# A change to a kernel

A Trainium2 kernel in Tile for eight cores. Each change is traced through the code before it is run; then its result is given, and at the end why.

## The inputs

From the reference program:

~~~python
kernel_name = 'mk_cond_seq_d2_seqx_r4_c2bbf0'
~~~

The reference program's inputs, by name, type and shape, before any split over the cores:

~~~text
x: bfloat16 [4, 512, 256]
cond_256: bfloat16 [4, 64]
L0_cond_Wd: bfloat16 [128, 256]
L0_cond_bd: bfloat16 [128]
L0_cond_Wu: bfloat16 [256, 128]
L0_cond_bu: bfloat16 [256]
L0_cond_Wdd: bfloat16 [32768, 64]
L0_cond_bdd: bfloat16 [32768]
L0_cond_Wdu: bfloat16 [32768, 64]
L0_cond_bdu: bfloat16 [32768]
L1_cond_attn_gamma_w: bfloat16 [256, 64]
L1_cond_attn_beta_w: bfloat16 [256, 64]
L1_cond_W_q: bfloat16 [256, 256]
L1_cond_W_k: bfloat16 [256, 256]
L1_cond_W_v: bfloat16 [256, 256]
L1_cond_W_o: bfloat16 [256, 256]
L1_cond_attn_alpha_w: bfloat16 [256, 64]
L1_cond_ffn_gamma_w: bfloat16 [256, 64]
L1_cond_ffn_beta_w: bfloat16 [256, 64]
L1_cond_gate_w: bfloat16 [1024, 256]
L1_cond_hidden_w: bfloat16 [1024, 256]
L1_cond_out_w: bfloat16 [256, 1024]
L1_cond_out_b: bfloat16 [256]
L1_cond_ffn_alpha_w: bfloat16 [256, 64]
~~~

## The kernel

This version passes the check below. Parts that the changes do not touch are left out, as marked.

~~~python
from contextlib import ExitStack
import concourse.bass as bass
from concourse import mybir
AF = mybir.ActivationFunctionType
ALU = mybir.AluOpType
AX = mybir.AxisListType
F32 = mybir.dt.float32
FR = mybir.dt.float32r
BF = mybir.dt.bfloat16
ALL8 = ("core_a", "core_b", "hbm")
P = 128
def input_shard_spec():
# ... lines 13 to 18 left out
        "L0_cond_Wd": (ALL8, None),
        "L0_cond_Wu": (ALL8, None),
    }
def kernel(tc, ins, outs):
    nc = tc.nc
    with ExitStack() as ctx:
        ctx.enter_context(nc.allow_low_precision(reason="bf16 operands, fp32 accumulation"))
        ctx.enter_context(nc.allow_non_contiguous_dma(reason="small strided loads"))
        sb = ctx.enter_context(tc.sbuf_pool(name="sb", bufs=1))
        ps = ctx.enter_context(tc.psum_pool(name="ps", bufs=1))
        def S2(shape, dt, name):
            return ps.tile(shape, dt, name=name, tag="st", bufs=2)
        def B1(shape, dt, name):
            return ps.tile(shape, dt, name=name, tag="x", bufs=3)
        oa = ps.tile([P, 512], F32, name="oa")
        rcvd = sb.tile([P, 8, 32], BF, name="rcvd")
        rcvu = sb.tile([P, 8, 32], BF, name="rcvu")
        ev = [sb.tile([P, 8, 256], BF, name=f"ev{t}") for t in range(2)]
        ctx.enter_context(tc.manual_schedule())
        V, A, T, G, SP = nc.vector, nc.scalar, nc.tensor, nc.gpsimd, nc.sync
        mm = T.matmul
        nc.scalar.preload_act_table_set("natural_log_exp_and_others")
        wdd = [sb.tile([P, 16, 64], BF, name=f"wdd{c}") for c in range(2)]
        wdu = [sb.tile([P, 16, 64], BF, name=f"wdu{c}") for c in range(2)]
        sdd = ins["L0_cond_Wdd"].rearrange("(p j) h -> p j h", j=32)
        sdu = ins["L0_cond_Wdu"].rearrange("(p j) h -> p j h", j=32)
        for c in range(2):
            SP.dma_start(out=wdd[c][:], in_=sdd[:, 16 * c:16 * c + 16, :])
        cond = ins["cond_256"]
        hb = sb.tile([8, P], BF, name="hb")
        V.memset(hb[:], 0.0)
        warm = sb.tile([P, P], BF, name="warm")
        V.memset(warm[:], 1.0)
        ident = sb.tile([P, P], BF, name="ident")
        V.memset(ident[:], 1.0)
        G.affine_select(ident[:], ident[:], pattern=[[-1, P]], compare_op=ALU.is_equal, fill=0.0, base=0, channel_multiplier=1)
        wd = sb.tile([16, 256], BF, name="wd")
        bdd = sb.tile([16, 256], BF, name="bdd")
        wu = sb.tile([32, P], BF, name="wu")
        bdu = sb.tile([32, P], BF, name="bdu")
        A.dma_start(out=wd[:], in_=ins["L0_cond_Wd"][:, :])
        A.dma_start(out=bdd[:], in_=ins["L0_cond_bdd"].rearrange("(n d) -> n d", d=256))
        for c in range(2):
            SP.dma_start(out=wdu[c][:], in_=sdu[:, 16 * c:16 * c + 16, :])
        G.dma_start(out=hb[0:4, 0:64], in_=cond[:, :])
        G.dma_start(out=hb[4:8, 64:128], in_=cond[:, :])
        G.dma_start(out=wu[:], in_=ins["L0_cond_Wu"][:, :])
        G.dma_start(out=bdu[:], in_=ins["L0_cond_bdu"].rearrange("(d n) -> d n", n=P))
        pid = SP.partition_id()
        half = pid % 2
        bat = pid // 2
        xs = [sb.tile([P, 2, 256], BF, name=f"xs{i}") for i in range(2)]
        x = ins["x"]
        SP.dma_start(out=xs[0][:], in_=x[0, bass.ds(half * 256, 256), :].rearrange("(t p) d -> p t d", p=P))
        SP.dma_start(out=xs[1][:], in_=x[0, bass.ds(256 - half * 256, 256), :].rearrange("(t p) d -> p t d", p=P))
        tb = sb.tile([P, 64], BF, name="tb")
        SP.dma_start(out=tb[:], in_=cond[bass.ds(bat, 1), :].rearrange("a h -> (a h)").partition_broadcast(P))
        bd = sb.tile([P, 2], BF, name="bd")
        for dup in range(2):
            A.dma_start(out=bd[64 * dup:64 * dup + 64, :], in_=ins["L0_cond_bd"].rearrange("(n two) -> n two", two=2))
        bur = sb.tile([1, 256], BF, name="bur")
        A.dma_start(out=bur[:], in_=ins["L0_cond_bu"].rearrange("(a d) -> a d", a=1))
        adw = sb.tile([P, 6, 2, 64], BF, name="adw")
        for i, nm in enumerate(["attn_gamma_w", "attn_beta_w", "attn_alpha_w", "ffn_gamma_w", "ffn_beta_w", "ffn_alpha_w"]):
            SP.dma_start(out=adw[:, i, :, :], in_=ins["L1_cond_" + nm].rearrange("(q two) h -> q two h", two=2))
        ob = sb.tile([P, 2], BF, name="ob")
        SP.dma_start(out=ob[:], in_=ins["L1_cond_out_b"].rearrange("(q two) -> q two", two=2))
        wn = {}
        for nm in ["W_q", "W_k", "W_v"]:
            t = sb.tile([P, 2, 256], BF, name="n" + nm)
            SP.dma_start(out=t[:], in_=ins["L1_cond_" + nm].rearrange("(oh op) d -> op oh d", op=P))
            wn[nm] = t
        wo = sb.tile([P, 2, 256], BF, name="wo")
        SP.dma_start(out=wo[:], in_=ins["L1_cond_W_o"].rearrange("(q two) d -> q two d", two=2))
        gw = sb.tile([P, 8, 256], BF, name="gw")
        hw = sb.tile([P, 8, 256], BF, name="hw")
        ow = sb.tile([P, 2, 1024], BF, name="ow")
        id10 = sb.tile([32, 32], BF, name="id10")
        identf = sb.tile([P, P], FR, name="identf")
        onerow = sb.tile([1, 512], BF, name="onerow")
# ... lines 99 to 104 stand in the diff
        wkT = sb.tile([P, 2, 16, 32], FR, name="wkT")
        vaug = sb.tile([P, 4, 16, 17], BF, name="vaug")
        blk4 = sb.tile([P, 4], BF, name="blk4")
        blk = sb.tile([P, 4, 32], BF, name="blk")
        V.memset(zer[:], 0.0)
        V.memset(blk4[:], 1.0)
        G.affine_select(blk4[:], blk4[:], pattern=[[-32, 4]], compare_op=ALU.is_ge, fill=0.0, base=0, channel_multiplier=1)
        G.affine_select(blk4[:], blk4[:], pattern=[[32, 4]], compare_op=ALU.is_ge, fill=0.0, base=15, channel_multiplier=-1)
        V.tensor_scalar_mul(id10[:], ident[0:32, 0:32], 10.0)
        V.memset(onerow[:], 1.0)
        V.memset(eps[:], 1e-6)
        V.memset(blk[:], 0.0)
        V.memset(vaug[:, :, :, 16:17], 1.0)
# ... lines 118 to 123 stand in the diff
        def fill(n):
            for _ in range(n):
                mm(oa[:, 440:512], lhsT=warm[:], rhs=warm[:, 0:72], start=True, stop=True, skip_group_check=True)
        fill(30)
        hT = sb.tile([P, 8], BF, name="hT")
        hypd = oa[:, 0:128].rearrange("p (n r b) -> p n r b", n=16, r=2)
        wT = [sb.tile([P, P, 16], BF, name=f"wT{k}") for k in range(2)]
        def hyp_tp(k, c):
            src = (wdd, wdu)[k][c]
            for hh, cp, al in ((0, V.tensor_copy, S2), (1, A.copy, B1)):
                tp = al([P, 4, P], BF, f"tp{k}{c}{hh}")
                for i in range(4):
                    T.transpose(tp[:, i, :], src[:, 8 * hh + 2 * i:8 * hh + 2 * i + 2, :].rearrange("p a h -> p (a h)"), ident[:])
                cp(wT[k][:, :, 8 * c + 4 * hh:8 * c + 4 * hh + 4], tp[:].rearrange("p i q -> p q i"))
        def bc4(ap, k, n):
            return ap.unsqueeze(2).to_broadcast([k, n, 4])
        hyp_tp(0, 0)
        hyp_tp(0, 1)
        hps = B1([P, 8], BF, "hps")
        T.transpose(hps[:], hb[:], ident[0:8, 0:8])
        V.tensor_copy(hT[:], hps[:])
        for r in range(2):
            mm(hypd[:, :, r, :], lhsT=wd[:, r::2], rhs=bc4(id10[0:16, 0:16], 16, 16), start=(r == 0), stop=False)
            mm(hypd[:, :, r, :], lhsT=bdd[:, r::2], rhs=bc4(ident[0:16, 0:16], 16, 16), start=False, stop=False)
        hyp_tp(1, 0)
        for n in range(16):
            mm(hypd[:, n, :, :], lhsT=wT[0][:, 8 * n:8 * n + 8, :].rearrange("p a b -> p (a b)"), rhs=hT[:], start=False, stop=(n == 15))
        sndd = sb.tile([P, 4, 2, 32], BF, name="sndd")
        sndu = sb.tile([P, 4, 2, 32], BF, name="sndu")
        V.tensor_scalar_mul(
            sndd[:], hypd.rearrange("p n r b -> p b (n r)").unsqueeze(2).to_broadcast([P, 4, 2, 32]), 0.1)
        cc = ctx.enter_context(tc.collective(
            replica_groups=[list(range(8))], shared_outs=[rcvd[:], rcvu[:], ev[0][:], ev[1][:]], sems=4))
        cs = cc.sems
        inc = cc.remote_dma_broadcast_einops(rcvd[:], sndd[:].rearrange("p b e f -> p (b e) f"), remote_sem=cs[0], rearrange="R p S f -> S p R f")
        cc.wait_inc(cs[0], inc, acquire=[rcvd[:]])
        hyp_tp(1, 1)
        hypu_t = B1([P, 512], F32, "hypu")
        hypu = hypu_t[:, 0:128].rearrange("p (d n b) -> p d n b", d=16, n=2)
        for dl2 in range(2):
            for par in range(2):
                o = hypu[64 * dl2:64 * dl2 + 64, :, par, :]
                mm(o, lhsT=wu[:, par::2], rhs=bc4(id10[:, dl2::2], 32, 16), start=(par == 0), stop=False, skip_group_check=True)
                mm(o, lhsT=bdu[:, par::2], rhs=bc4(ident[0:32, dl2:32:2], 32, 16), start=False, stop=False, skip_group_check=True)
        xT = [sb.tile([P, 2, 256], BF, name=f"xT{i}") for i in range(2)]
        for i in range(2):
            xp = B1([P, 2, 256], BF, f"xp{i}")
            for t in range(2):
                for r in range(2):
                    T.transpose(xp[:, r, P * t:P * t + P], xs[i][:, t, r::2], ident[:])
            (V.tensor_copy, A.copy)[i](xT[i][:], xp[:])
        for dl in range(16):
            mm(hypu[:, dl, :, :], lhsT=wT[1][:, 8 * dl:8 * dl + 8, :].rearrange("p a b -> p (a b)"), rhs=hT[:], start=False, stop=True, skip_group_check=True)
        V.tensor_scalar_mul(
            sndu[:], hypu.rearrange("p d n b -> p b (d n)").unsqueeze(2).to_broadcast([P, 4, 2, 32]), 0.1)
        inc = cc.remote_dma_broadcast_einops(rcvu[:], sndu[:].rearrange("p b e f -> p (b e) f"), remote_sem=cs[1], rearrange="R p S f -> S p R f")
        cc.wait_inc(cs[1], inc, acquire=[rcvu[:]])
        G.dma_start(out=gw[:], in_=ins["L1_cond_gate_w"].rearrange("(c p) d -> p c d", p=P))
        G.dma_start(out=hw[:], in_=ins["L1_cond_hidden_w"].rearrange("(c p) d -> p c d", p=P))
# ... lines 183 to 189 stand in the diff
                    for dup in range(2):
                        mm(dn[par][64 * dup:64 * dup + 64, 256 * i:256 * i + 256], lhsT=rd[:, 2 * par + r::4], rhs=xT[i][:, r, :],
                           start=(r == 0 and i == 0), stop=True, skip_group_check=True)
# ... lines 193 to 229 stand in the diff
            for r in range(2):
                mm(up[:, r, :], lhsT=ru[64 * r:64 * r + 64, par::2], rhs=dnT[par][64 * r:64 * r + 64, :], start=False, stop=True, skip_group_check=True)
        for r in range(2):
            A.activation(sq[r][:], up[:, r, :], AF.Square)
        def w_tp(nm, src, cp, dst, view):
            tp = B1([P, 2, 2, P], BF, "t" + nm)
            for a in range(2):
                for b in range(2):
                    T.transpose(tp[:, a, b, :], src(a, b), ident[:])
            cp(dst, view(tp))
        wvT = sb.tile([P, 2, 256], FR, name="wvT")
        woT = sb.tile([P, 2, 2, P], BF, name="woT")
        heads = lambda tp: tp[:].rearrange("p r o (h e) -> p r (o h) e", e=16)
        w_tp("q", lambda r, oh: wn["W_q"][:, oh, r::2], A.copy, wqT[:, :, :, 0:16], heads)
# ... lines 244 to 359 stand in the diff
        h2 = [sb.tile([P, 2, P], BF, name=f"h2{t}") for t in range(2)]
        aT = [sb.tile([P, 8, P], BF, name=f"aT{t}") for t in range(2)]
# ... lines 362 to 367 stand in the diff
                x2.extend(B1([P, 512], F32, f"x2p{t}") for t in range(2))
            for t in range(2):
                ts = slice(P * t, P * t + P)
                for r in range(2):
                    mm(x2[t][:, P * r:P * r + P], lhsT=identf[:], rhs=x1T[:, r, ts], start=(r == 0), stop=True, skip_group_check=True)
                for r in range(2):
                    mm(x2[t][:, P * r:P * r + P], lhsT=woT[:, 0, r, :], rhs=oT[0][:, ts], start=False, stop=True, skip_group_check=True)
        def proj_b():
            for t in range(2):
                ts = slice(P * t, P * t + P)
# ... lines 378 to 419 stand in the diff
                V.scalar_tensor_tensor(h2a[:, t, r, :], x2v[:, r, :], ada[:, GF, r:r + 1], rs2[:, t], op0=ALU.mult, op1=ALU.mult)
            for r in range(2):
                V.tensor_scalar_add(h2[t][:, r, :], h2a[:, t, r, :], ada[:, BF_, r:r + 1])
        def post5(x2, t):
            x2v = x2[:, 0:256].rearrange("p (r q) -> p r q", r=2)
# ... lines 425 to 431 stand in the diff
        bad = sb.tile([P, 1], BF, name="bad")
        badi = sb.tile([1, 1], mybir.dt.int32, name="badi")
        V.tensor_reduce(mn[:], ssum[:].rearrange("p g t j -> p (g t j)"), axis=AX.X, op=ALU.min)
        V.tensor_scalar(bad[:], mn[:], 1e-30, None, op0=ALU.is_lt)
        badp = oa[0:1, 400:401]
        mm(badp, lhsT=bad[:], rhs=ones[:, 0:1], start=True, stop=True)
        V.tensor_copy(badi[:], badp)
        fill(8)
        for t in range(2):
            post2(x2[t], t)
            fill(4)
        flag = nc.values_load(badi[0:1, 0:1])
        with tc.If(flag > 0):
            kst = sb.tile([P, 512], FR, name="kst")
            qst = sb.tile([P, 256], FR, name="qst")
            qAs = sb.tile([P, 256], FR, name="qAs")
            vst = sb.tile([P, 4, 4, 17], BF, name="vst")
            mexp = sb.tile([P, 2, P], BF, name="mexp")
            ons = sb.tile([P, 2, 4, 16], BF, name="ons")
            V.memset(mexp[:], 0.0)
            with tc.For_i(0, 4, 1) as gi:
                V.tensor_copy(kst[:], kT[:, bass.ds(gi, 1), :].rearrange("p a k -> p (a k)").bitcast(F32))
                V.tensor_copy(qst[:], qT[:, bass.ds(gi, 1), :].rearrange("p a k -> p (a k)").bitcast(F32))
                V.tensor_copy(vst[:], vaug[:, :, bass.ds(gi * 4, 4), :])
                for j in range(4):
                    pr = slice(32 * j, 32 * j + 32)
                    s_ = S2([P, 2, 512], F32, f"s{j}")
                    for t in range(2):
                        mm(s_[:, t, :], lhsT=qst[pr, P * t:P * t + P], rhs=kst[pr, :], start=True, stop=True)
                    V.tensor_reduce(mexp[:, :, 32 * j + 16:32 * j + 17], s_[:], axis=AX.X, op=ALU.max, negate=True)
                qq = oa[:, 0:256]
                mm(qq, lhsT=identf[:], rhs=qst[:], start=True, stop=True)
                for t in range(2):
                    mm(qq[:, P * t:P * t + P], lhsT=mexp[:, t, :], rhs=ident[:], start=False, stop=True, skip_group_check=True)
                A.copy(qAs[:], qq)
                for j in range(4):
                    pr = slice(32 * j, 32 * j + 32)
                    st = S2([P, 4, 256], F32, f"sf{j}")
                    for kt in range(4):
                        mm(st[:, kt, :], lhsT=kst[pr, P * kt:P * kt + P], rhs=qAs[pr, :], start=True, stop=True)
                    pt = sb.tile([P, 4, 256], BF, name=f"pf{j}", tag="pf", bufs=1)
                    A.activation(pt[:], st[:], AF.Exp, scale=0.25)
                    for t in range(2):
                        for kt in range(4):
                            mm(og[:, t, j, :], lhsT=pt[:, kt, P * t:P * t + P], rhs=vst[:, kt, j, :], start=(kt == 0), stop=(kt == 3))
                V.reciprocal(rc[:, 0], og[:, :, :, 16])
                V.tensor_tensor(ons[:], og[:, :, :, 0:16], rc[:, 0].unsqueeze(3).to_broadcast([P, 2, 4, 16]), op=ALU.mult)
                V.tensor_copy(on[:, :, bass.ds(gi * 64, 64)], ons[:].rearrange("p t j e -> p t (j e)"))
            for ih in range(2):
# ... lines 481 to 494 stand in the diff
                for c in range(4):
                    for r in range(2):
                        mm(gh[:, k, c, :], lhsT=w[r][:, 4 * c4 + c, :], rhs=h2[t][:, r, :], start=(r == 0), stop=(r == 1))
            c_ = slice(4 * c4, 4 * c4 + 4)
            A.activation(sg[t][:, c_, :], gh[:, 0], AF.Silu)
            V.tensor_tensor(aT[t][:, c_, :], gh[:, 1], sg[t][:, c_, :], op=ALU.mult)
        fin = [oa[:, 256 * t:256 * t + 256] for t in range(2)]
        cpy = []
        def down(t, c4):
            op = fin[t]
            if c4 == 0:
                for r in range(2):
                    mm(op[:, r::2], lhsT=x2b[:, t, r, :], rhs=identf[:], start=(r == 0), stop=False, skip_group_check=True)
            for c in range(4):
                mm(op.rearrange("p (q r) -> p r q", r=2), lhsT=aT[t][:, 4 * c4 + c, :], rhs=owT[c4][:, c, :, :], start=False, stop=(c4 == 1 and c == 3), skip_group_check=True)
            if c4 == 1:
                cpy.append(A.copy(mine[t][:], op))
                inc = cc.remote_dma_broadcast_einops(ev[t][:], mine[t][:], remote_sem=cs[2 + t], repeat="R p f -> S p R f")
                cc.wait_inc(cs[2 + t], inc, acquire=[ev[t][:]])
        fill(24)
        gate_hid(0, 0)
        gate_hid(0, 1)
        down(0, 0)
        gate_hid(1, 0)
        down(0, 1)
        gate_hid(1, 1)
        down(1, 0)
        down(1, 1)
        st0 = SP.dma_start(out=out[0], in_=ev[0][:])
        tc.add_manual_dep(st0.ins, cpy[1].ins.name, mybir.DependencyInfo(mybir.DependencyClass.Sync, mybir.DependencyReason.DATA), reason="second gather first")
        SP.dma_start(out=out[1], in_=ev[1][:])
~~~

## The check

Each version is built for the chip and then run in the instruction-level simulator with its race detector on. The run must end, and the outputs must be finite and agree with the reference within bounds. A version can fail by a data race, a semaphore race, a deadlock, NaN or inf, wrong values, a read of memory that it has not written, or a refusal by the build. The simulator fills memory that was never written with NaN and refuses most reads of bytes that still belong to an earlier tile. Tile gives a tile its slot at its first write; tiles of one tag take their slots in the order in which the code first writes them, while other ready work may be reordered; a deadlock over slots is found when the kernel is built. The race detector takes semaphore waits and drains, with what follows from them, as order. Queue order serves between TensorE's matmuls and transposes, except in the row-tile case below; on another engine it does not order a compute instruction's write after an earlier compute instruction's read, whatever the distance. It also counts as data races, when nothing orders them, two engines on one PSUM bank and 32-partition quadrant, reads included; two matmuls from different row tiles of one tiling mode into one bank and quadrant; and two Pool instructions in which different Q7 cores both read or both write the same 16 partitions, the cores being counted from each operand's start partition. A wait on an engine's compute instruction covers its earlier compute instructions. Most reads of SBUF or PSUM bytes last written under another tensor's name are refused, padding included.

## Change 1, to the kernel above

~~~diff
--- before.py
+++ after.py
@@ -99,6 +99,8 @@
         ones = warm
         eps = sb.tile([P, 1], F32, name="eps")
         onecol = sb.tile([P, 1], F32, name="onecol")
+        win = sb.tile([P, 1], F32, name="win")
+        mean_w = sb.tile([P, P], BF, name="mean_w")
         negm = sb.tile([P, 1], F32, name="negm")
         zer = sb.tile([P, 2, 16, 16], F32, name="zer")
         wqT = sb.tile([P, 2, 16, 32], FR, name="wqT")
@@ -118,6 +120,8 @@
         V.tensor_copy(identf[:], ident[:])
         V.reduce_sum(onecol[:], ident[:].rearrange("p (j i) -> p j i", i=32)[:, :, 16], axis=AX.X)
         V.tensor_scalar_mul(negm[:], onecol[:], -1.005)
+        V.tensor_scalar_mul(win[:], onecol[:], 300.0)
+        V.memset(mean_w[:], 1.0 / 256)
         V.tensor_copy(blk[:, :, 16], blk4[:])
         V.tensor_copy(wqT[:, :, :, 16:32], zer[:])
         A.copy(wkT[:, :, :, 16:32], zer[:])
@@ -183,7 +187,10 @@
         G.dma_start(out=ow[:], in_=ins["L1_cond_out_w"].rearrange("(q two) d -> q two d", two=2))
         rd = rcvd[:].rearrange("p c f -> p (c f)")
         dn = [B1([P, 512], F32, f"dn{par}") for par in range(2)]
-        fill(6)
+        up = S2([P, 2, 512], F32, "up")
+        for r in range(2):
+            for i in range(2):
+                mm(up[:, r, 256 * i:256 * i + 256], lhsT=ident[:], rhs=xT[i][:, r, :], start=(i == 0), stop=True, skip_group_check=True)
         for r in range(2):
             for i in range(2):
                 for par in range(2):
@@ -193,37 +200,20 @@
         dnT = [sb.tile([P, 512], BF, name=f"dnT{par}") for par in range(2)]
         V.tensor_scalar(dnT[0][:], dn[0][:], bd[:, 0:1], 0.0, op0=ALU.add, op1=ALU.max)
         A.activation(dnT[1][:], dn[1][:], AF.Relu, bias=bd[:, 1:2])
-        up = S2([P, 2, 512], F32, "up")
-        for r in range(2):
-            mm(up[:, r, :], lhsT=bur[:, r::2], rhs=onerow[:], start=True, stop=True)
-            for t in range(4):
-                mm(up[:, r, P * t:P * t + P], lhsT=xs[t // 2][:, t % 2, r::2], rhs=ident[:], start=False, stop=True, skip_group_check=True)
+        for r in range(2):
+            mm(up[:, r, :], lhsT=bur[:, r::2], rhs=onerow[:], start=False, stop=True, skip_group_check=True)
         adm = sb.tile([P, 6, 2, 64], BF, name="adm")
         V.tensor_tensor(adm[:], adw[:], tb[:].unsqueeze(1).unsqueeze(1).to_broadcast([P, 6, 2, 64]), op=ALU.mult)
         ada = sb.tile([P, 6, 2], F32, name="ada")
-        beta = sb.tile([P, 2, 2], FR, name="beta")
         fob = sb.tile([P, 2], F32, name="fob")
         GA, BA, AA, GF, BF_, AF_ = range(6)
         V.reduce_sum(ada[:], adm[:], axis=AX.X)
-        V.tensor_copy(beta[:], ada[:, BA, :].unsqueeze(2).to_broadcast([P, 2, 2]))
         V.tensor_tensor(fob[:], ob[:], ada[:, AF_, :], op=ALU.mult)
         for r in range(2):
             V.tensor_scalar_mul(wo[:, r, :], wo[:, r, :], ada[:, AA, r:r + 1])
         gwT = [sb.tile([P, 8, P], BF, name=f"gwT{r}") for r in range(2)]
         hwT = [sb.tile([P, 8, P], BF, name=f"hwT{r}") for r in range(2)]
         owT = [sb.tile([P, 4, 2, P], BF, name=f"owT{i}") for i in range(2)]
-        def ffn_tp(k, i, cp):
-            tp = B1([P, 8, P], BF, f"tpf{k}{i}")
-            if k < 2:
-                src, dst = ((gw, gwT), (hw, hwT))[k]
-                for c in range(8):
-                    T.transpose(tp[:, c, :], src[:, c, i::2], ident[:])
-                cp(dst[i][:], tp[:])
-            else:
-                for c in range(4):
-                    for r in range(2):
-                        T.transpose(tp[:, 2 * c + r, :], ow[:, r, P * (4 * i + c):P * (4 * i + c) + P], ident[:])
-                cp(owT[i][:], tp[:].rearrange("p (c r) q -> p c r q", r=2))
         ru = rcvu[:].rearrange("p c f -> p (c f)")
         sq = [sb.tile([P, 512], BF, name=f"sq{r}") for r in range(2)]
         for par in range(2):
@@ -244,116 +234,28 @@
         w_tp("k", lambda r, oh: wn["W_k"][:, oh, r::2], V.tensor_copy, wkT[:, :, :, 0:16], heads)
         ms = B1([P, 512], F32, "ms")
         for r in range(2):
-            mm(ms[:], lhsT=ones[:], rhs=sq[r][:], start=(r == 0), stop=(r == 1))
-        lg = sb.tile([P, 512], F32, name="lg")
+            mm(ms[:], lhsT=mean_w[:], rhs=sq[r][:], start=(r == 0), stop=(r == 1))
         rs = sb.tile([P, 512], F32, name="rs")
-        A.activation(lg[:], ms[:], AF.Ln, bias=eps[:], scale=1.0 / 256)
-        A.activation(rs[:], lg[:], AF.Exp, scale=-0.5)
-        w_tp("v", lambda r, oh: wn["W_v"][:, oh, r::2], V.tensor_copy, wvT[:], lambda tp: tp[:].rearrange("p r o c -> p r (o c)"))
-        ffn_tp(0, 0, V.tensor_copy)
-        ffn_tp(0, 1, A.copy)
-        w_tp("o", lambda ih, r: wo[:, r, P * ih:P * ih + P], A.copy, woT[:], lambda tp: tp[:])
         x1T = sb.tile([P, 2, 256], FR, name="x1T")
-        h1 = sb.tile([P, 2, 512], FR, name="h1")
+        h1 = sb.tile([P, 2, 512], F32, name="h1")
+        h1b = sb.tile([P, 2, 512], FR, name="h1b")
+        h1c = sb.tile([P, 2, 512], FR, name="h1c")
         hs = sb.tile([P, 2], F32, name="hs")
-        for r in range(2):
-            V.scalar_tensor_tensor(h1[:, r, :], up[:, r, :], ada[:, GA, r:r + 1], rs[:], op0=ALU.mult, op1=ALU.mult, accum_out=hs[:, r:r + 1])
-        hm = sb.tile([P, 2, 2], FR, name="hm")
-        V.tensor_scalar_mul(hm[:], hs[:].unsqueeze(2).to_broadcast([P, 2, 2]), -1.0 / 512)
+        hm = sb.tile([P, 2], F32, name="hm")
         kT = sb.tile([P, 4, 512], FR, name="kT")
         qT = sb.tile([P, 4, 256], FR, name="qT")
         qA = [sb.tile([P, 256], FR, name=f"qA{g}") for g in range(4)]
-        kbias = sb.tile([P, 4], F32, name="kbias")
         ksq = [sb.tile([P, 512], BF, name=f"ksq{g}") for g in range(4)]
         qsq = [sb.tile([P, 256], BF, name=f"qsq{g}") for g in range(4)]
         R2 = sb.tile([P, 4], F32, name="R2")
         lnq = [sb.tile([P, 256], F32, name=f"lnq{g}") for g in range(4)]
-        kmb = oa[:, 412:420].rearrange("p (k two) -> p k two", two=2)
-        bb = oa[:, 400:412].rearrange("p (k two) -> p k two", two=2)
-        qvb = sb.tile([P, 6], F32, name="qvb")
-        def beta_terms():
-            for g in range(4):
-                for r in range(2):
-                    mm(bb[:, g, :], lhsT=wqT[:, r, 4 * g:4 * g + 4, :].rearrange("p a b -> p (a b)"), rhs=beta[:, r, :], start=(r == 0), stop=(r == 1))
-            for ih in range(2):
-                for r in range(2):
-                    mm(bb[:, 4 + ih, :], lhsT=wvT[:, r, P * ih:P * ih + P], rhs=beta[:, r, :], start=(r == 0), stop=(r == 1))
-            V.scalar_tensor_tensor(qvb[:, 0:4], onecol[:].to_broadcast([P, 4]), 260.0, bb[:, 0:4, 0], op0=ALU.mult, op1=ALU.add)
-            V.tensor_copy(qvb[:, 4:6], bb[:, 4:6, 0])
-        def prep_a(g, first=False):
-            kp = B1([P, 512], F32, f"kp{g}")
-            wk = [wkT[:, r, 4 * g:4 * g + 4, :].rearrange("p a b -> p (a b)") for r in range(2)]
-            for r in range(2):
-                mm(kp[:], lhsT=wk[r], rhs=h1[:, r, :], start=(r == 0), stop=(r == 1))
-            for r in range(2):
-                mm(kmb[:, g, :], lhsT=wk[r], rhs=hm[:, r, :], start=(r == 0), stop=(r == 1))
-            V.tensor_scalar_add(kbias[:, g:g + 1], kmb[:, g, 0:1], onecol[:])
-            V.tensor_scalar_add(kT[:, g, :], kp[:], kbias[:, g:g + 1])
-            qp = B1([P, 256], F32, f"qp{g}")
-            for r in range(2):
-                mm(qp[:], lhsT=wqT[:, r, 4 * g:4 * g + 4, :].rearrange("p a b -> p (a b)"), rhs=h1[:, r, 0:256], start=(r == 0), stop=(r == 1))
-            if first:
-                beta_terms()
-            V.tensor_scalar_add(qT[:, g, :], qp[:], qvb[:, g:g + 1])
-            if first:
-                A.activation(ksq[g][:], kT[:, g, :].bitcast(F32), AF.Square)
-                A.activation(qsq[g][:], qT[:, g, :].bitcast(F32), AF.Square)
-            else:
-                G.tensor_tensor(ksq[g][:], kT[:, g, :].bitcast(F32), kT[:, g, :].bitcast(F32), op=ALU.mult)
-                G.tensor_tensor(qsq[g][:], qT[:, g, :].bitcast(F32), qT[:, g, :].bitcast(F32), op=ALU.mult)
-        def prep_b(g):
-            kb = B1([P, 512], F32, f"kb{g}")
-            mm(kb[:], lhsT=blk[:].rearrange("p j i -> p (j i)"), rhs=ksq[g][:], start=True, stop=True)
-            V.reduce_max(R2[:, g:g + 1], kb[:], axis=AX.X)
-            qb = B1([P, 256], F32, f"qb{g}")
-            mm(qb[:], lhsT=blk[:].rearrange("p j i -> p (j i)"), rhs=qsq[g][:], start=True, stop=True)
-            A.activation(lnq[g][:], qb[:], AF.Ln, bias=eps[:], scale=R2[:, g:g + 1])
-            A.activation(lnq[g][:], lnq[g][:], AF.Exp, scale=0.5)
-            V.scalar_tensor_tensor(qA[g][:], lnq[g][:], negm[:], qT[:, g, :].bitcast(F32), op0=ALU.mult, op1=ALU.add)
-        def vproj(t2, cp):
-            vp = B1([P, 2, 256], F32, f"vp{t2}")
-            for t in range(2):
-                for r in range(2):
-                    tt = 2 * t2 + t
-                    mm(vp[:, t, :], lhsT=h1[:, r, P * tt:P * tt + P], rhs=wvT[:, r, :], start=(r == 0), stop=(r == 1))
-            cp(vaug[:, 2 * t2:2 * t2 + 2, :, 0:16], vp[:].rearrange("p t (h e) -> p t h e", e=16))
         on = sb.tile([P, 2, 256], BF, name="on")
         ssum = sb.tile([P, 4, 2, 4], F32, name="ssum")
         rc = sb.tile([P, 4, 2, 4], F32, name="rc")
         og = oa[:, 256:392].rearrange("p (t j e) -> p t j e", t=2, j=4)
-        pts = {}
-        def st_exp(p, c):
-            st = S2([P, 2, 2, 256], F32, f"st{p}{c}")
-            g = p // 2
-            for k2 in range(2):
-                for hh in range(2):
-                    j = 2 * (p % 2) + hh
-                    pr = slice(32 * j, 32 * j + 32)
-                    kt = 2 * c + k2
-                    mm(st[:, hh, k2, :], lhsT=kT[pr, g, P * kt:P * kt + P], rhs=qA[g][pr, :], start=True, stop=True)
-            pt = sb.tile([P, 2, 2, 256], BF, name=f"pt{p}{c}", tag="pt", bufs=5)
-            A.activation(pt[:], st[:], AF.Exp, scale=0.25)
-            pts[p, c] = pt
-        def pv(p):
-            for hh in range(2):
-                h = 2 * p + hh
-                for t in range(2):
-                    for kt in range(4):
-                        mm(og[:, t, h % 4, :], lhsT=pts[p, kt // 2][:, hh, kt % 2, P * t:P * t + P], rhs=vaug[:, kt, h, :], start=(kt == 0), stop=(kt == 3))
-        def norm(g):
-            V.tensor_scalar_max(ssum[:, g], og[:, :, :, 16], 1e-36)
-            V.reciprocal(rc[:, g], ssum[:, g])
-            V.tensor_tensor(
-                on[:, :, 64 * g:64 * g + 64].rearrange("p t (j e) -> p t j e", e=16),
-                og[:, :, :, 0:16], rc[:, g].unsqueeze(3).to_broadcast([P, 2, 4, 16]), op=ALU.mult)
         oT = [sb.tile([P, 256], BF, name=f"oT{ih}") for ih in range(2)]
-        def o_tp(ih):
-            otp = B1([P, 256], BF, f"otp{ih}")
-            for t in range(2):
-                T.transpose(otp[:, P * t:P * t + P], on[:, t, P * ih:P * ih + P], ident[:])
-            V.tensor_scalar_add(oT[ih][:], otp[:], qvb[:, 4 + ih:5 + ih])
+        pts = [[sb.tile([P, 2, 2, 256], BF, name=f"pt{p}{c}", tag="pt", bufs=8) for c in range(2)] for p in range(8)]
         sq2 = sb.tile([P, 2, 2, P], BF, name="sq2")
-        lg2 = sb.tile([P, 2, P], F32, name="lg2")
         rs2 = sb.tile([P, 2, P], F32, name="rs2")
         x2b = sb.tile([P, 2, 2, P], FR, name="x2b")
         h2a = sb.tile([P, 2, 2, P], F32, name="h2a")
@@ -362,6 +264,96 @@
         sg = [sb.tile([P, 8, P], BF, name=f"sg{t}") for t in range(2)]
         mine = [sb.tile([P, 256], BF, name=f"mine{t}") for t in range(2)]
         out = outs[0].rearrange("b l d -> (b l) d").rearrange("(R t p) d -> t p R d", t=2, p=P)
+        x2 = []
+        W = {}
+        ops = {}
+        def op(name, eng, dur, deps, fn, alloc=None, uses=(), avail=0.0):
+            ops[name] = dict(eng=eng, dur=dur, deps=list(deps), fn=fn, alloc=alloc, uses=list(uses), avail=avail)
+        def wk_(w, r, g):
+            return w[:, r, 4 * g:4 * g + 4, :].rearrange("p a b -> p (a b)")
+        def f_rs():
+            A.activation(rs[:], ms[:], AF.Ln, bias=eps[:])
+            A.activation(rs[:], rs[:], AF.Exp, scale=-0.5)
+        def f_h1(r):
+            V.scalar_tensor_tensor(h1[:, r, :], up[:, r, :], ada[:, GA, r:r + 1], rs[:], op0=ALU.mult, op1=ALU.mult, accum_out=hs[:, r:r + 1])
+        def f_hm(r):
+            V.tensor_scalar_mul(hm[:, r:r + 1], hs[:, r:r + 1], -1.0 / 512)
+        def f_tp(key, n, mk, dt=BF, shape=None):
+            W[key] = B1(shape, dt, key)
+            mk(W[key])
+        def f_ffn(k, i):
+            tp = W[f"tf{k}{i}"] = B1([P, 8, P], BF, f"tf{k}{i}")
+            if k < 2:
+                for c in range(8):
+                    T.transpose(tp[:, c, :], (gw, hw)[k][:, c, i::2], ident[:])
+            else:
+                for c in range(4):
+                    for r in range(2):
+                        T.transpose(tp[:, 2 * c + r, :], ow[:, r, P * (4 * i + c):P * (4 * i + c) + P], ident[:])
+        def f_ffnev(k, i, cp):
+            tp = W[f"tf{k}{i}"]
+            if k < 2:
+                cp((gwT, hwT)[k][i][:], tp[:])
+            else:
+                cp(owT[i][:], tp[:].rearrange("p (c r) q -> p c r q", r=2))
+        def f_wt(nm):
+            tp = W["tw" + nm] = B1([P, 2, 2, P], BF, "tw" + nm)
+            for a in range(2):
+                for b in range(2):
+                    src = wo[:, b, P * a:P * a + P] if nm == "o" else wn["W_v"][:, b, a::2]
+                    T.transpose(tp[:, a, b, :], src, ident[:])
+        def f_kp(g):
+            kp = W[f"kp{g}"] = B1([P, 512], F32, f"kp{g}")
+            for r in range(2):
+                mm(kp[:], lhsT=wk_(wkT, r, g), rhs=h1c[:, r, :], start=(r == 0), stop=(r == 1))
+        def f_qp(g):
+            qp = W[f"qp{g}"] = B1([P, 256], F32, f"qp{g}")
+            for r in range(2):
+                mm(qp[:], lhsT=wk_(wqT, r, g), rhs=h1b[:, r, 0:256], start=(r == 0), stop=(r == 1))
+        def f_sq(dst, src, g, n):
+            if g == 0:
+                A.activation(dst[g][:], W[n + "p0"][:], AF.Square)
+            else:
+                G.tensor_tensor(dst[g][:], src[:, g, :].bitcast(F32), src[:, g, :].bitcast(F32), op=ALU.mult)
+        def f_blk(key, src, n):
+            W[key] = B1([P, n], F32, key)
+            mm(W[key][:], lhsT=blk[:].rearrange("p j i -> p (j i)"), rhs=src[:], start=True, stop=True)
+        def f_ln(g):
+            A.activation(lnq[g][:], W[f"qb{g}"][:], AF.Ln, bias=eps[:], scale=R2[:, g:g + 1])
+            A.activation(lnq[g][:], lnq[g][:], AF.Exp, scale=0.5)
+        def f_v(t2):
+            vp = W[f"vp{t2}"] = B1([P, 2, 256], F32, f"vp{t2}")
+            for t in range(2):
+                for r in range(2):
+                    tt = 2 * t2 + t
+                    mm(vp[:, t, :], lhsT=h1b[:, r, P * tt:P * tt + P], rhs=wvT[:, r, :], start=(r == 0), stop=(r == 1))
+        def f_st(p, c):
+            st = W[f"st{p}{c}"] = S2([P, 2, 2, 256], F32, f"st{p}{c}")
+            g = p // 2
+            for k2 in range(2):
+                for hh in range(2):
+                    j = 2 * (p % 2) + hh
+                    pr = slice(32 * j, 32 * j + 32)
+                    kt = 2 * c + k2
+                    mm(st[:, hh, k2, :], lhsT=kT[pr, g, P * kt:P * kt + P], rhs=qA[g][pr, :], start=True, stop=True)
+        def f_pv(p):
+            for hh in range(2):
+                h = 2 * p + hh
+                for t in range(2):
+                    for kt in range(4):
+                        mm(og[:, t, h % 4, :], lhsT=pts[p][kt // 2][:, hh, kt % 2, P * t:P * t + P], rhs=vaug[:, kt, h, :], start=(kt == 0), stop=(kt == 3))
+        def f_norm(g):
+            V.tensor_scalar_max(ssum[:, g], og[:, :, :, 16], 1e-36)
+            V.reciprocal(rc[:, g], ssum[:, g])
+            V.tensor_tensor(
+                on[:, :, 64 * g:64 * g + 64].rearrange("p t (j e) -> p t j e", e=16),
+                og[:, :, :, 0:16], rc[:, g].unsqueeze(3).to_broadcast([P, 2, 4, 16]), op=ALU.mult)
+        def f_otp(ih):
+            otp = W[f"otp{ih}"] = B1([P, 256], BF, f"otp{ih}")
+            for t in range(2):
+                T.transpose(otp[:, P * t:P * t + P], on[:, t, P * ih:P * ih + P], ident[:])
+        def f_oT(ih):
+            V.tensor_copy(oT[ih][:], W[f"otp{ih}"][:])
         x2 = []
         def proj_a():
             if not x2:
@@ -378,42 +370,125 @@
                 for r in range(2):
                     mm(x2[t][:, P * r:P * r + P], lhsT=woT[:, 1, r, :], rhs=oT[1][:, ts], start=False, stop=True, skip_group_check=True)
                 A.activation(sq2[:, t], x2[t][:, 0:256].rearrange("p (r q) -> p r q", r=2), AF.Square)
-        prep_a(0, True)
-        V.tensor_copy(x1T[:], up[:, :, 0:256])
-        vproj(0, V.tensor_copy)
-        ffn_tp(1, 0, A.copy)
-        prep_b(0)
-        prep_a(1)
-        vproj(1, V.tensor_copy)
-        ffn_tp(1, 1, A.copy)
-        def ow_scale(r):
-            G.tensor_scalar_mul(ow[:, r, :], ow[:, r, :], ada[:, AF_, r:r + 1])
-        ow_scale(0)
-        extra = {
-            0: lambda: (prep_b(1), prep_a(2)),
-            1: lambda: (prep_b(2), ow_scale(1)),
-            2: lambda: prep_a(3),
-            3: lambda: prep_b(3),
-            5: lambda: ffn_tp(2, 0, V.tensor_copy),
-            6: lambda: (ffn_tp(2, 1, V.tensor_copy), o_tp(0), proj_a()),
-        }
-        for p in range(9):
-            if p < 8:
-                st_exp(p, 0)
-                st_exp(p, 1)
-            if p >= 1:
-                pv(p - 1)
-                if p % 2 == 0:
-                    norm(p // 2 - 1)
-            if p in extra:
-                extra[p]()
+        CP = {"A": A.copy, "V": V.tensor_copy}
+        op("rs", "A", 1.3, [], f_rs, uses=["ms"])
+        for r in range(2):
+            op(f"h1{r}", "V", .66, ["rs"], lambda r=r: f_h1(r), uses=["up"])
+            op(f"hm{r}", "V", .07, [f"h1{r}"], lambda r=r: f_hm(r))
+            op(f"h1c{r}", "V", .40, [f"hm{r}"], lambda r=r: V.tensor_scalar_add(h1c[:, r, :], h1[:, r, :], hm[:, r:r + 1]))
+            op(f"h1b{r}", "A", .57, [f"h1{r}"], lambda r=r: A.activation(h1b[:, r, :], h1[:, r, :], AF.Identity, bias=ada[:, BA, r:r + 1]))
+        op("x1T", "A", .50, ["h11"], lambda: A.copy(x1T[:], up[:, :, 0:256]), uses=["up"])
+        op("twv", "T", .28, [], lambda: f_wt("v"), alloc="x")
+        op("wv", "A", .50, ["twv"], lambda: A.copy(wvT[:], W["twv"][:].rearrange("p r o c -> p r (o c)")), uses=["twv"])
+        op("two", "T", .28, [], lambda: f_wt("o"), alloc="x")
+        op("wo", "A", .50, ["two"], lambda: A.copy(woT[:], W["two"][:]), uses=["two"])
+        FE = {(0, 0): "A", (0, 1): "A", (1, 0): "A", (1, 1): "A", (2, 0): "V", (2, 1): "V"}
+        for r in range(2):
+            op(f"ows{r}", "V", .35, [], lambda r=r: V.tensor_scalar_mul(ow[:, r, :], ow[:, r, :], ada[:, AF_, r:r + 1]), avail=4.8)
+        for (k, i), e in FE.items():
+            op(f"tf{k}{i}", "T", .53, ["ows0", "ows1"] if k == 2 else [], lambda k=k, i=i: f_ffn(k, i), alloc="x", avail=(1.2, 3.0, 4.8)[k])
+            op(f"ff{k}{i}", e, .9 if e == "A" else .6, [f"tf{k}{i}"], lambda k=k, i=i, e=e: f_ffnev(k, i, CP[e]), uses=[f"tf{k}{i}"])
+        for g in range(4):
+            first = g == 0
+            op(f"kp{g}", "T", .55, ["h1c0", "h1c1"], lambda g=g: f_kp(g), alloc="x")
+            op(f"qp{g}", "T", .30, ["h1b0", "h1b1"], lambda g=g: f_qp(g), alloc="x")
+            op(f"ksq{g}", "A" if first else "G", .57 if first else 1.25, ["kp0" if first else f"kT{g}"], lambda g=g: f_sq(ksq, kT, g, "k"), uses=["kp0"] if first else [])
+            op(f"qsq{g}", "A" if first else "G", .31 if first else .7, ["qp0" if first else f"qT{g}"], lambda g=g: f_sq(qsq, qT, g, "q"), uses=["qp0"] if first else [])
+            op(f"kT{g}", "V", .66, [f"kp{g}"] + (["ksq0"] if first else []), lambda g=g: V.tensor_scalar_add(kT[:, g, :], W[f"kp{g}"][:], onecol[:]), uses=[f"kp{g}"])
+            op(f"qT{g}", "V", .39, [f"qp{g}"] + (["qsq0"] if first else []), lambda g=g: V.tensor_scalar_add(qT[:, g, :], W[f"qp{g}"][:], win[:]), uses=[f"qp{g}"])
+            op(f"kb{g}", "T", .27, [f"ksq{g}"], lambda g=g: f_blk(f"kb{g}", ksq[g], 512), alloc="x")
+            op(f"qb{g}", "T", .14, [f"qsq{g}", f"kb{g}"], lambda g=g: f_blk(f"qb{g}", qsq[g], 256), alloc="x")
+            op(f"R2{g}", "V", .60, [f"kb{g}"], lambda g=g: V.reduce_max(R2[:, g:g + 1], W[f"kb{g}"][:], axis=AX.X), uses=[f"kb{g}"])
+            op(f"ln{g}", "A", .9, [f"R2{g}", f"qb{g}"], lambda g=g: f_ln(g), uses=[f"qb{g}"])
+            op(f"qA{g}", "V", .40, [f"ln{g}", f"qT{g}"], lambda g=g: V.scalar_tensor_tensor(qA[g][:], lnq[g][:], negm[:], qT[:, g, :].bitcast(F32), op0=ALU.mult, op1=ALU.add))
+        for t2 in range(2):
+            op(f"vp{t2}", "T", .55, ["h1b0", "h1b1", "wv"], lambda t2=t2: f_v(t2), alloc="x")
+            op(f"vv{t2}", "V", .60, [f"vp{t2}"], lambda t2=t2: V.tensor_copy(vaug[:, 2 * t2:2 * t2 + 2, :, 0:16], W[f"vp{t2}"][:].rearrange("p t (h e) -> p t h e", e=16)), uses=[f"vp{t2}"])
+        prev = None
+        for p in range(8):
+            for c in range(2):
+                op(f"st{p}{c}", "T", .32, [f"kT{p // 2}", f"qA{p // 2}"] + ([prev.replace("ex", "st")] if prev else []), lambda p=p, c=c: f_st(p, c), alloc="st")
+                op(f"ex{p}{c}", "A", .91, [f"st{p}{c}"] + ([prev] if prev else []), lambda p=p, c=c: A.activation(pts[p][c][:], W[f"st{p}{c}"][:], AF.Exp, scale=0.25), uses=[f"st{p}{c}"])
+                prev = f"ex{p}{c}"
+            op(f"pv{p}", "T", .42, [f"ex{p}0", f"ex{p}1", "vv0", "vv1"] + ([f"norm{p // 2 - 1}"] if p >= 2 else []), lambda p=p: f_pv(p))
+            if p % 2:
+                op(f"norm{p // 2}", "V", .62, [f"pv{p}"], lambda p=p: f_norm(p // 2))
+        op("otp0", "T", .14, ["norm1"], lambda: f_otp(0), alloc="x")
+        op("oT0", "V", .26, ["otp0"], lambda: f_oT(0), uses=["otp0"])
+        op("pra", "T", .9, ["oT0", "x1T", "wo"] + [f"qA{g}" for g in range(4)] + ["vv1"] + [f"ff{k}{i}" for k, i in FE], proj_a)
+        op("end", "T", 0.0, ["norm3", "pra"], lambda: None)
+        def schedule():
+            LAT = {("T", "T"): 0.03, ("V", "V"): 0.1, ("A", "A"): 0.15, ("G", "G"): 0.1}
+            succ = {n: [] for n in ops}
+            for n, o in ops.items():
+                for d in o["deps"]:
+                    succ[d].append(n)
+            prio = {}
+            def path(n):
+                if n not in prio:
+                    prio[n] = ops[n]["dur"] + max((path(m) + 0.2 for m in succ[n]), default=0.0)
+                return prio[n]
+            for n in ops:
+                path(n)
+            users = {}
+            for n, o in ops.items():
+                for u in o["uses"]:
+                    users.setdefault(u, []).append(n)
+            rings = {"x": [None, None, "ms"], "st": [None, "up"]}
+            free = {"T": 0.3, "V": 0.3, "A": 0.0, "G": 0.0}
+            end = {}
+            todo = set(ops)
+            order = []
+            def start(n):
+                o = ops[n]
+                t = max(free[o["eng"]], o["avail"])
+                for d in o["deps"]:
+                    if d not in end:
+                        return None
+                    t = max(t, end[d] + LAT.get((ops[d]["eng"], o["eng"]), 0.2))
+                if o["alloc"]:
+                    old = rings[o["alloc"]][0]
+                    if old:
+                        for u in users.get(old, []):
+                            if u not in end:
+                                return None
+                            t = max(t, end[u] + 0.15)
+                return t
+            while todo:
+                best = None
+                for e in free:
+                    cand = [(start(n), n) for n in todo if ops[n]["eng"] == e]
+                    cand = [(t, n) for t, n in cand if t is not None]
+                    if not cand:
+                        continue
+                    ts, top = min(cand, key=lambda c: (-prio[c[1]], c[0], c[1]))
+                    fit = [(t, n) for t, n in cand if t + ops[n]["dur"] <= ts + 0.12]
+                    if fit:
+                        ts, top = min(fit, key=lambda c: (-prio[c[1]], c[0], c[1]))
+                    if best is None or (ts, -prio[top], top) < best[0]:
+                        best = ((ts, -prio[top], top), ts, top)
+                _, ts, n = best
+                o = ops[n]
+                gap = ts - free[o["eng"]]
+                if o["alloc"]:
+                    rings[o["alloc"]].pop(0)
+                    rings[o["alloc"]].append(n)
+                free[o["eng"]] = end[n] = ts + o["dur"]
+                todo.remove(n)
+                order.append((ts, n, gap))
+            return order
+        for ts, n, gap in schedule():
+            o = ops[n]
+            if o["eng"] == "T" and gap > 0.25 and (ts < 9.5):
+                fill(min(int(gap / 0.05), 24))
+            o["fn"]()
         def post2(x2, t):
             ms2 = x2[:, 256:384]
             for r in range(2):
-                mm(ms2, lhsT=ones[:], rhs=sq2[:, t, r, :], start=(r == 0), stop=(r == 1))
+                mm(ms2, lhsT=mean_w[:], rhs=sq2[:, t, r, :], start=(r == 0), stop=(r == 1))
         def post3(x2, t):
-            A.activation(lg2[:, t], x2[:, 256:384], AF.Ln, bias=eps[:], scale=1.0 / 256)
-            A.activation(rs2[:, t], lg2[:, t], AF.Exp, scale=-0.5)
+            A.activation(rs2[:, t], x2[:, 256:384], AF.Ln, bias=eps[:])
+            A.activation(rs2[:, t], rs2[:, t], AF.Exp, scale=-0.5)
         def post4(x2, t):
             x2v = x2[:, 0:256].rearrange("p (r q) -> p r q", r=2)
             for r in range(2):
@@ -425,7 +500,8 @@
             for r in range(2):
                 V.tensor_scalar_add(x2b[:, t, r, :], x2v[:, r, :], fob[:, r:r + 1])
         fill(8)
-        o_tp(1)
+        f_otp(1)
+        f_oT(1)
         fill(8)
         proj_b()
         mn = sb.tile([P, 1], F32, name="mn")
@@ -481,14 +557,18 @@
                 otp = oa[:, 0:128].bitcast(BF)
                 for t in range(2):
                     T.transpose(otp[:, P * t:P * t + P], on[:, t, P * ih:P * ih + P], ident[:])
-                V.tensor_scalar_add(oT[ih][:], otp, qvb[:, 4 + ih:5 + ih])
+                V.tensor_copy(oT[ih][:], otp)
             proj_a()
             proj_b()
             for t in range(2):
                 post2(x2[t], t)
-        for f in (post3, post4, post5):
-            for t in range(2):
-                f(x2[t], t)
+        for t in range(2):
+            post3(x2[t], t)
+        nc.scalar.preload_act_table_set("silu_and_others")
+        for t in range(2):
+            post4(x2[t], t)
+        for t in range(2):
+            post5(x2[t], t)
         def gate_hid(t, c4):
             gh = S2([P, 2, 4, P], F32, f"gh{t}{c4}")
             for k, w in enumerate((gwT, hwT)):
~~~

### Trace

1. Hunks in order.
 - New tiles `win` and `mean_w`, written by V.
 - `up` (tag "st") is allocated earlier and filled by identity matmuls from `xT`. `fill(6)` goes.
 - The bias matmul turns to `start=False`. `beta` and `ffn_tp` go.
 - `ms` uses `mean_w`. `h1` is F32, with `h1b` and `h1c` in FR. `qvb`, `kmb`, `bb`, `lg` and `lg2` go.
 - `pts` becomes 16 tiles, tag "pt", bufs 5 to 8.
 - The hand order of the attention section is replaced by `op(...)` records and `schedule()`, which chooses the trace order.
 - The tail uses `f_otp(1)`, `f_oT(1)` and plain copies. The Silu table preload is new.

2. `up`. Each `up[:, r, :]` is 512 fp32, one bank. i=0 starts and clears the bank. i=1 has `start=False` onto columns 256..511 whose bits are clear, so it overwrites. `bur` then adds over set bits. `xT[i][:, r, :]` holds the transposes of `xs[i]` that the old matmuls added, so values agree. All are T instructions in order. Closed.

3. Statistics. 1/256 is exact in bf16, and a sum with weight 1/256 equals the old sum times scale 1/256. `rs` is rewritten in place by Exp, and the framework inserts the wait. Closed.

4. Algebra. `h1c = h1 - mean` feeds k. `h1b = h1 + beta` feeds q and v, replacing `qvb` on q and on `oT`. `win` is 300 where 260 stood: the exponent bound is 75, exp(75) is about 4e32, and 512 of them about 2e35, finite in fp32. `ksq0` and `qsq0` read `kp0`/`qp0` without row 16, but `blk` has zero weight there. Closed.

5. Slots of tag "x". `rings["x"] = [None, None, "ms"]` matches the code: `ms` is the newest, the two before it already have their readers. `pra` depends on all `ff`, all `qA`, `vv1`, and through `norm1` on `vv0`, so the two `x2` tiles come after every other user. `otp1` takes the third slot. Closed. For "st", `st01` follows h10, h11 and x1T, the users of `up`. Closed.

6. Which records order the PV matmuls? `pv{p}` depends on its two `ex`, `vv0`, `vv1`, and for p>=2 the previous `norm`. The norm is `op(f"norm{p // 2}", "V", .62, [f"pv{p}"], ...)` under `if p % 2`. So norm0 names pv1 only. pv0, pv2, pv4 and pv6 have no successor at all. Their priority is 0.42, the lowest of real work, while pv1 has about 5.5 through norm0, pv3, norm1 and so on. Does the timing model put pv0 before norm0 anyway?

7. Early trips of `schedule()`.
 - rs 0–1.3; twv 0.3, two 0.58; wv 1.3–1.8, wo 1.8–2.3; h10 1.5–2.16, h11 2.16–2.82, then hm0.
 - tf00, tf01, tf10 take the three "x" slots by 3.5.
 - kp0 waits for ff00 (A 3.59–4.49): 4.64–5.19. qp0 waits for ff01: 5.54.
 - kb0 waits for ff10: 7.40. qb0 7.75, R20 7.87–8.47, ln0 8.67–9.57, qA0 9.77–10.17.
 - st00 10.37, ex00 10.89–11.80, ex01 11.95–12.86.
 - x1T lands about 7.5, so st01 is not held.

8. Where do vp0 and vp1 fall? Their path is about 7.1, and kp1, kp2, kp3, kb3 (9.3) and qb3 (8.4) are longer. The slots go in turn to kp1, qp1, kp2 (9.72), kb1, qb1, qp2, kp3 (12.57), kb2, qb2 and qp3, which ranks above vp0 and takes the slot ahead of st20. The next slot goes to kb3, which is ready at 15.6 and ranks higher. The ring is then [qb2, qp3, kb3]. The head frees only after ln2, whose priority is about ex30's, so A runs it after ex21, at roughly 18.1–19.0. Then qb3, then vp0 and vp1 around 19.3, and vv1 ends near 20.7.

9. So pv0 and pv1, both needing vv1, become ready together near 20.9, though ex01 and ex11 were long done. T prefers pv1. When pv1 ends near 21.3, norm0 can start at +0.2. T's next pick ranks st41 (about 21.3) far above pv0, so pv0 comes near 21.6. The loop picks the smallest start, so norm0 is traced before pv0.

10. Consequence. `f_norm(0)` reads `og[:, :, :, 16]` for all four j. pv1 has written j=2,3 only. j=0,1 of `oa[:, 256:392]` have no printed earlier writer: `hypd` is columns 0..127, `fill` is 440..511. The framework takes dependencies in trace order, so norm0 waits for nothing that would write them. The read meets never-written PSUM. Later groups would mix an old group's heads j=0,1 in the same way.

11. ex40 is traced about 21.3 and needs one of the eight slots, while pv0, which reads pts[0][0], is traced shortly after. On T, pv0 waits on norm0, which waits on pv1, and st50, which would need ex40, comes later. No cycle appears in this order, though a longer delay of pv0 past st50 would make one. How the builder treats a tile with readers traced after its successor's write is not shown.

12. The rest. `ow` scaling on V precedes `tf2*` by its deps. `fill` in `oa` between records is on other columns, and each PV group completes inside one record. The Silu preload stands after all Ln/Exp. `mean_w` as `lhsT` is bf16 with bf16 `sq`. `silu_and_others` is a name the Trainium skill does not list. Nothing further is found.

13. Weighing. The hand-computed schedule could be off by a few tenths, and a swap in the slot order would let vp1 go earlier and hide the missing edge. As traced, vp1 is held for several microseconds, and nothing in the graph keeps pv0 ahead of norm0. The likeliest first failure is norm0 reading unwritten `og` elements; NaN from the same read or a "pt" slot deadlock come next.

Verdict before the run: it reads memory that it has not written, or goes out of bounds (chance of passing: 36 in 100).

### Result

The version deadlocked.

~~~text
concourse.bass_interp.DeadlockException: Deadlock detected!
Tile pt40_461 (needed by I-742, InstActivation from kernel.py::411) is waiting for a slot of tag 'pt' of pool 'sb' (bufs=8); all of that tag's slots are held by pt00_453, pt01_454, pt10_455, pt11_456, pt20_457, pt21_458, pt30_459, pt31_460.
Tile st50_750 (needed by I-751, InstMatmult from kernel.py::338) is waiting for a slot of tag 'st' of pool 'ps' (bufs=2); all of that tag's slots are held by st40_732, st41_743.
If the tiles on a line above must be live at the same time, raise bufs= for their tag or give some of them another tag.
Core 0, ins I-749, InstActivation from kernel.py::411 deadlocked waiting for instruction I-742, InstActivation from kernel.py::411 to start in instruction I-749
Core 0, ins I-752, InstMatmult from kernel.py::338 deadlocked waiting for instruction I-751, InstMatmult from kernel.py::338 to start in instruction I-752
Core 0, ins I-753, InstMatmult from kernel.py::338 deadlocked waiting for instruction I-751, InstMatmult from kernel.py::338 to start in instruction I-753
Core 0, ins I-755, InstMatmult from kernel.py::344 deadlocked waiting for instruction I-754, InstMatmult from kernel.py::338 to start in instruction I-755
Core 0, ins I-756, InstMatmult from kernel.py::344 deadlocked waiting for instruction I-755, InstMatmult from kernel.py::344 to start in instruction I-756
Core 0, ins I-757, InstMatmult from kernel.py::344 deadlocked waiting for instruction I-756, InstMatmult from kernels/tile
~~~

## Trying a fix

The message says that `pt40` finds its eight slots held by `pt00` to `pt31`, and `st50` finds its two held by `st40` and `st41`. `ex40` needs a slot of tag `pt`, which `pv0` or another `pv` would free. `st50` needs `st40` freed by `ex40`. TensorE is held at `st50`, so `pv0` and every other `pv` stand behind it: a cycle. The queued instruction at line 344 is likely a PV matmul; the message is cut. The change set this off: `rings` models "x" and "st" but not "pt", and no record orders `pv{p}` before `ex{p+4}`. Sixteen tiles share eight slots, so each later `ex` has to come behind a `pv` that frees a slot, and naming `pv{p - 4}` does that. An edge also keeps order where priorities shift. The same slip sits in `norm`, which names only the odd `pv` yet reads all four heads.

~~~diff
--- before.py
+++ after.py
@@ -409,9 +409,9 @@
             for c in range(2):
                 op(f"st{p}{c}", "T", .32, [f"kT{p // 2}", f"qA{p // 2}"] + ([prev.replace("ex", "st")] if prev else []), lambda p=p, c=c: f_st(p, c), alloc="st")
-                op(f"ex{p}{c}", "A", .91, [f"st{p}{c}"] + ([prev] if prev else []), lambda p=p, c=c: A.activation(pts[p][c][:], W[f"st{p}{c}"][:], AF.Exp, scale=0.25), uses=[f"st{p}{c}"])
+                op(f"ex{p}{c}", "A", .91, [f"st{p}{c}"] + ([prev] if prev else []) + ([f"pv{p - 4}"] if p >= 4 else []), lambda p=p, c=c: A.activation(pts[p][c][:], W[f"st{p}{c}"][:], AF.Exp, scale=0.25), uses=[f"st{p}{c}"])
                 prev = f"ex{p}{c}"
             op(f"pv{p}", "T", .42, [f"ex{p}0", f"ex{p}1", "vv0", "vv1"] + ([f"norm{p // 2 - 1}"] if p >= 2 else []), lambda p=p: f_pv(p))
             if p % 2:
-                op(f"norm{p // 2}", "V", .62, [f"pv{p}"], lambda p=p: f_norm(p // 2))
+                op(f"norm{p // 2}", "V", .62, [f"pv{p - 1}", f"pv{p}"], lambda p=p: f_norm(p // 2))
         op("otp0", "T", .14, ["norm1"], lambda: f_otp(0), alloc="x")
         op("oT0", "V", .26, ["otp0"], lambda: f_oT(0), uses=["otp0"])
~~~

`pv0` is now traced before `ex40`, and `st50` after it, so TensorE reaches the reader that frees `pt00`; the same holds for the other reused pairs. Each `norm` follows both of its PV groups and reads only written columns. The new edges form no cycle, since no `vp` or projection record depends on a late `ex`, and they add no tile. Priorities do move, and values behind the deadlock have not been seen, which is the main risk left. Chance of passing: 77 in 100.

The patched version was refused by the build.

~~~text
(Matmult: I-1242)Source Kernel "test_kernel:timed_kernel"File "kernel.py",line 587 [INTERNAL_ERROR] [NCC_IXCG864] ISA check failed - Please open a support ticket at https:/issues/new. You may also be able to obtain more information using the 'XLA_IR_DEBUG' and 'XLA_HLO_DEBUG' environment variables.
~~~

### A second try, on top of the first

The deadlock is gone and a fault that it hid now shows. The message names a Matmult, I-1242, at line 587, and "ISA check failed", but no operand or rule. Counting from the last hunk's header, line 587 is `mm(op[:, r::2], lhsT=x2b[:, t, r, :], rhs=identf[:], ...)`, which the change does not touch and which passed before. The access patterns are the same, so the refusal likely comes from what the change altered around it: addresses or the waits that the instruction carries. Its operands are `FR`, and a float32r matmul loads its own weights in one instruction. The next `mm` writes the same columns with bf16 operands and is not named. The repair gives line 587 that form, with `x2b` in `BF` against `ident`. `x2b` has no other printed reader.

~~~diff
--- before.py
+++ after.py
@@ -258,5 +258,5 @@
         sq2 = sb.tile([P, 2, 2, P], BF, name="sq2")
         rs2 = sb.tile([P, 2, P], F32, name="rs2")
-        x2b = sb.tile([P, 2, 2, P], FR, name="x2b")
+        x2b = sb.tile([P, 2, 2, P], BF, name="x2b")
         h2a = sb.tile([P, 2, 2, P], F32, name="h2a")
         h2 = [sb.tile([P, 2, P], BF, name=f"h2{t}") for t in range(2)]
@@ -585,5 +585,5 @@
             if c4 == 0:
                 for r in range(2):
-                    mm(op[:, r::2], lhsT=x2b[:, t, r, :], rhs=identf[:], start=(r == 0), stop=False, skip_group_check=True)
+                    mm(op[:, r::2], lhsT=x2b[:, t, r, :], rhs=ident[:], start=(r == 0), stop=False, skip_group_check=True)
             for c in range(4):
                 mm(op.rearrange("p (q r) -> p r q", r=2), lhsT=aT[t][:, 4 * c4 + c, :], rhs=owT[c4][:, c, :, :], start=False, stop=(c4 == 1 and c == 3), skip_group_check=True)
~~~

Line 587 becomes a bf16 matmul like its neighbour, so a refusal tied to the float32r form should go. The product with `ident` is exact. The new cost is one bf16 rounding of the residual before a result that is stored in bf16 anyway. The rule behind the refusal is inferred, not named: it may name another instruction next, and the values have still not been compared. Chance of passing: 50 in 100.

The patched version passed the check.

The run confirms that the ordering edges and the bf16 form of line 587 together pass; the patched version was not run on a chip. The edges cure the deadlock and ask only for order that slot reuse and the reads of `og` need. The second `norm` edge was not tested alone. The residual `x2b` gives up float32r precision. The rule behind the refusal stays unproven, since the message names none and the bf16 form removes every float32r operand of line 587.

## Why change 1 failed

The deciding rule is that a tile waits at its first write while its tag's slots are all held, and a slot is freed only after the last use of the tile that holds it; here that use, a PV matmul, was queued on TensorE behind `st50`, which itself waited for `ex40`. Before the change the hand-written loop protected these lines: it emitted `pv(p - 1)` right after the two exps of `p`, so `bufs=5` was enough.

The second fault came from the compiler, after the order was whole. It refused the float32r matmul of `x2b` against `identf` into `op[:, r::2]`, and accepted the bf16 matmul of the same shape. The kernel before the change built with the float32r form, so that form is not illegal by itself; which condition the change altered is not shown by the runs.

On a chip. The build stops while the instructions are being ordered, so no program exists and nothing reaches a chip.

The trace in hindsight. Step 11 reached the right place and closed it wrongly: "No cycle appears in this order, though a longer delay of pv0 past st50 would make one." It trusted step 9's estimates near 21. pt10 and pt11 are still held in the message, so pv1 had not run before st50 either, contrary to step 9. Step 9 starts from step 8's end of vv1 near 20.7, so that estimate, or its place against the `st` records, was off too. By the trace's own numbers st50 could start near 22.4, less than 1 µs after its pv0 at 21.6, too small a margin for a hand simulation. The printed code showed the structural gap: `rings` has no "pt" entry, so nothing keeps ex40 behind pv0.

Step 13 also ranked badly. A slot deadlock is found at the build, before any simulated read of `og`, so it deserved first place.

Steps 6 and 10 found a genuine second gap: no edge makes norm0 follow pv0. The patched version adds that edge, and no run shows whether the gap alone would have struck. No step foresaw the compiler's refusal at line 587, a line that the change leaves as it was.

To carry over. When a kernel's emission order comes from its own list scheduler, check that every tag with fewer slots than tiles is either in the scheduler's ring model, with the last readers as `uses`, or ordered by dependencies that reach those readers, directly or through other records. If neither is there, do not close it on estimated times.
